# A change to a kernel

A Trainium2 kernel in raw Bass. Each change is traced through the code before it is run; then its result is given, and at the end why.

## The inputs

From the reference program:

~~~python
kernel_name = 'mk_metaformer_d4_conv_nhwc384_r4_c60a18'
~~~

The reference program's inputs, by name, type and shape:

~~~text
x: float32 [16, 16, 16, 96]
L0_conv_Wqkv: float32 [96, 288]
L0_conv_bqkv: float32 [288]
L0_conv_Wm: float32 [96, 96]
L0_conv_bm: float32 [96]
L0_conv_rel_table: float32 [49, 3]
L0_ffn_W1: float32 [384, 96]
L0_ffn_b1: float32 [384]
L0_ffn_W2: float32 [96, 384]
L0_ffn_b2: float32 [96]
L1_conv_w_qkv: float32 [96, 288]
L1_conv_w_out: float32 [96, 96]
L1_conv_b_out: float32 [96]
L1_ffn_gate_w: float32 [96, 4]
L1_ffn_gate_b: float32 [4]
L1_ffn_w1: float32 [4, 96, 384]
L1_ffn_b1: float32 [4, 384]
L1_ffn_w2: float32 [4, 384, 96]
L1_ffn_b2: float32 [4, 96]
L2_conv_w_pw1: float32 [96, 192]
L2_conv_star_scale: float32 [1]
L2_conv_star_bias: float32 [1]
L2_conv_w1: float32 [2, 8, 24, 24]
L2_conv_b1: float32 [2, 8, 24]
L2_conv_w2: float32 [2, 8, 24, 24]
L2_conv_b2: float32 [2, 8, 24]
L2_conv_w_pw2: float32 [192, 96]
L2_ffn_gate_w: float32 [96, 4]
L2_ffn_gate_b: float32 [4]
L2_ffn_w1: float32 [4, 96, 384]
L2_ffn_b1: float32 [4, 384]
L2_ffn_w2: float32 [4, 384, 96]
L2_ffn_b2: float32 [4, 96]
L3_conv_pwconv1_w: float32 [96, 192]
L3_conv_act1_scale: float32 [1]
L3_conv_act1_bias: float32 [1]
L3_conv_fc1_w: float32 [96, 24]
L3_conv_mlp_scale: float32 [1]
L3_conv_mlp_bias: float32 [1]
L3_conv_fc2_w: float32 [24, 768]
L3_conv_complex_weights: float32 [14, 8, 4, 2]
L3_conv_pwconv2_w: float32 [192, 96]
L3_ffn_gate_w: float32 [96, 4]
L3_ffn_gate_b: float32 [4]
L3_ffn_w1: float32 [4, 96, 384]
L3_ffn_b1: float32 [4, 384]
L3_ffn_w2: float32 [4, 384, 96]
L3_ffn_b2: float32 [4, 96]
~~~

## The kernel

This version passes the check below. Parts that the changes do not touch are left out, as marked.

~~~python
import numpy as np
import concourse.bass as bass
from concourse import mybir
from contextlib import ExitStack
F32 = mybir.dt.float32
F32R = mybir.dt.float32r
ALU = mybir.AluOpType
ACT = mybir.ActivationFunctionType
AX = mybir.AxisListType
P = 128
IMGS, HW, C = 16, 16, 96
TOK = IMGS * HW * HW
TILES = TOK // P
GT = 4
GROUPS = TILES // GT
GTOK = GT * P
HEADS, DH = 3, 32
QSCALE = DH ** -0.5
HID, EXP = 384, 4
CH = HID // P
CK = EXP * CH
MED = 192
WF = HW // 2 + 1
FR = HW * WF
NF = 4
BIG = 1e30
LAMBDA = 0.01
QB, QEPS = 128.0, 1e-5
QCLIP = float(np.float32(QB - QEPS))
FT = 6
FG = 5
EULER = float(np.e)
EPS_C, EPS_T = 1e-6, 1e-5
def ds(start, n):
    return bass.ds(start, n)
def program(nc, a, out):
    ctx = ExitStack()
    with ctx:
        def sb(name, shape, dt=F32):
            return ctx.enter_context(nc.sbuf_tensor(name, shape, dt))
        def sem(name):
            return ctx.enter_context(nc.semaphore(name))
        PS = ctx.enter_context(nc.psum_tensor("PS", [P, 8, 512], F32))
        def bank(i, n=512, rows=P):
            return PS[0:rows, i, 0:n]
        TB = bank(7, 512, C)
        X = sb("X", [P, TILES * C])
# ... lines 48 to 58 left out
        XN = sb("XN", [P, GT, C])
        XH = [sb(f"XH{i}", [P, GTOK], F32R) for i in range(2)]
        XL = [sb(f"XL{i}", [P, GTOK], F32R) for i in range(2)]
# ... lines 62 to 65 left out
        WM = [sb(f"WM{i}", [C + 1, C]) for i in range(2)]
        rel = sb("rel", [49, HEADS])
        BI = sb("BI", [P, HEADS, 32])
# ... lines 69 to 71 left out
        V = sb("V", [P, GT, C])
        SC = sb("SC", [P, HEADS, GT, 64])
        mx = sb("mx", [P, HEADS * GT])
        PF = sb("PF", [P, HEADS, GT, P])
        PT = sb("PT", [P, HEADS, GTOK])
        sm = sb("sm", [P, HEADS * GT])
        rc = sb("rc", [P, HEADS * GT])
        OT = sb("OT", [C + 1, GTOK])
# ... lines 80 to 92 left out
        FH = sb("FH", [P, FT * P], F32R)
        FL = sb("FL", [P, FT * P], F32R)
# ... lines 95 to 106 left out
        GW = [sb(f"GW{i}", [P, 2 * EXP], F32R) for i in range(3)]
        gs = sb("gs", [P, GT, 2 * EXP])
        B2 = [sb(f"B2_{i}", [P, EXP, C]) for i in range(3)]
        GB = PF[:].rearrange("p h t j -> p (h t j)")[:, 0:GT * EXP * C].rearrange("p (t e c) -> p t e c", t=GT, e=EXP)
        H = [sb(f"H{i}", [P, CK, GTOK]) for i in range(2)]
# ... lines 112 to 117 left out
        rk = sb("rk", [P, GT, EXP])
        me = sb("me", [P, GT, EXP])
        s1 = sb("s1", [P, GT])
        s0 = sb("s0", [P, GT])
        G = sb("G", [P, GT, EXP])
        FDFT = sb("FDFT", [P, 2, 2 * FR])
        GDFT = sb("GDFT", [C, 3, HW * HW])
        PWr = [sb(f"PWr{i}", [C, w]) for i, w in enumerate((2 * P, MED))]
        PWh = [sb(f"PWh{i}", [C, w], F32R) for i, w in enumerate((2 * P, MED))]
        PWl = [sb(f"PWl{i}", [C, w], F32R) for i, w in enumerate((2 * P, MED))]
        PO = [sb(f"PO{i}", [k, 2, C]) for i, k in enumerate((P, C))]
        SBc = [sb(f"SBc{i}", [P, 2]) for i in range(2)]
        BL, BK, BR = 8, 24, 32
        BW = [sb(f"BW{i}", [P, BL // 2, P]) for i in range(2)]
        BB = [sb(f"BB{i}", [P, BL // 2]) for i in range(2)]
        hflat = [H[i][:, :, :].rearrange("p a b -> p (a b)") for i in range(2)]
        WID = (2 * P, MED)
        R, HH = ([hflat[0][:, o:o + GT * w].rearrange("p (t m) -> p t m", t=GT) for w in WID] for o in (0, 1024))
        XP = [hflat[0][:, o:o + 1152].rearrange("p (q i f) -> p q i f", q=4, i=2) for o in (2048, 3200)]
        O1 = hflat[0][:, 4352:4352 + 1152].rearrange("p (q n) -> p q n", q=4)
        Z = hflat[1][:, 4608:4608 + 1152].rearrange("p (q n) -> p q n", q=4)
        CL = hflat[1][:, 0:1152].rearrange("p (q n) -> p q n", q=4)
        ZX = hflat[1][:, 1152:2304].rearrange("p (q n) -> p q n", q=4)
        XF = [hflat[0][0:C, o:o + 1152].rearrange("p (c r i f) -> p c r i f", c=2, r=2, i=2) for o in (2048, 3200)]
        OU = [hflat[1][0:k, 2304:2304 + 1152].rearrange("p (c i n) -> p c i n", c=2, i=2) for k in (P, C)]
        PSs = hflat[1][0:C, 3456:3456 + 576].rearrange("p (i n) -> p i n", i=2)
        PA = [hflat[1][:, o:o + HEADS * GTOK].rearrange("p (h t) -> p h t", h=HEADS) for o in (3072, 4608)]
        kT = hflat[0][:, 4608:4608 + HEADS * GTOK].rearrange("p (h t) -> p h t", h=HEADS)
        Y1 = [hflat[1][:, o:o + CH * FT * P].rearrange("p (c n) -> p c n", c=CH) for o in (0, CH * FT * P)]
        FX = hflat[0][:, CH * FT * P:CH * FT * P + FT * C].rearrange("p (t c) -> p t c", t=FT)
        FT_BANKS = (slice(0, 2), slice(5, 7))
        YH = hflat[0][:, 0:CH * FT * P].rearrange("p (c n) -> p c n", c=CH)
        EH = hflat[0][0:49, 0:16 * P].rearrange("p (j n) -> p j n", j=16)
        cwx = sb("cwx", [112, 2 * NF])
        RB = sb("RB", [112, FR])
        CW = sb("CW", [NF, 3 * FR])
        CWS = sb("CWS", [P, 3 * FR], F32R)
# ... lines 155 to 167 left out
        RT = [sb(f"RT{i}", [P, 4, C], F32R) for i in range(2)]
        MA = hflat[1][0:C, 0:1152].rearrange("p (q r n) -> p q r n", q=4, r=2)
        MB = hflat[1][0:C, 1152:2304].rearrange("p (q r n) -> p q r n", q=4, r=2)
        xin, x_first, watt, wffn, wmoe, wfft = (sem(n) for n in ("xin", "x_first", "watt", "wffn", "wmoe", "wfft"))
# ... lines 172 to 186 left out
        up_pe, gelu_a, dn_pe, gate_v, gexp_p, comb_v = (
            sem(n) for n in ("up_pe", "gelu_a", "dn_pe", "gate_v", "gexp_p", "comb_v"))
        part_v = sem("part_v")
        h_pe, r_a, sq_a, h_v, dft_pe, xf_a, m1_pe, o1_a, m2_pe, z_a = (
            sem(n) for n in ("h_pe", "r_a", "sq_a", "h_v", "dft_pe", "xf_a", "m1_pe", "o1_a", "m2_pe", "z_a"))
        c_v, zx_p, o_v, pp_pe, ps_a, id_pe = (sem(n) for n in ("c_v", "zx_p", "o_v", "pp_pe", "ps_a", "id_pe"))
        cw_pe, cw_a, w_pe, prod_v, y_p, pool_v, f1_pe, rt_a, rt_v, f2_pe, rt_pe, rt_x, le_a = (
            sem(n) for n in ("cw_pe", "cw_a", "w_pe", "prod_v", "y_p", "pool_v", "f1_pe", "rt_a", "rt_v", "f2_pe",
                             "rt_pe", "rt_x", "le_a"))
        cw_v, rt_h, sq_v = sem("cw_v"), sem("rt_h"), sem("sq_v")
        stored, rt_m, gb_p = (sem(n) for n in ("stored", "rt_m", "gb_p"))
        block = ctx.enter_context(nc.Block())
        EW, MW = (4, 14, 18), 8
        NGV = 13
        AB = 8
        NWFFT = 4 + 2 + 4 + 5 + 2 * (8 + 4) + 5
        BY_IMAGE = (0, 2, 1, 3)
        DB, PB, IB = ((3, 5, 4, 6), (6, 5, 4, 0)), ((0, 1), (2, 1)), (2, 3)
        def xt(g, t):
            return X[:, ds(g * (GT * C) + t * C, C)]
        def xg(g):
            return X[:, ds(g * (GT * C), GT * C)]
        def walk(eng, body, first, lo, hi, last):
            for g in range(first, lo):
                body(g, g % 2)
            with eng.Fori(0, (hi + 1 - lo) // 2) as pair:
                body(2 * pair + lo, lo % 2)
                body(2 * pair + (lo + 1), 1 - lo % 2)
            for g in range(hi + 1, last + 1):
                body(g, g % 2)
        def has(g, n, least=0, most=GROUPS - 1):
            return not isinstance(g, int) or least <= g + n <= most
        def after(eng, s, value):
            if not (isinstance(value, int) and value <= 0):
                eng.wait_ge(s, value)
        def attention_walk(eng, body):
            walk(eng, body, -2, 1, 4, GROUPS - 1)
        def moe_walk(eng, body):
            walk(eng, body, -1, 1, 4, GROUPS - 1)
        def mixer_walk(eng, body):
            walk(eng, body, -1, 1, 4, GROUPS - 1)
        PREPS = {0: 7, 2: 9, 3: 9, 4: 9, 5: 9, 6: 9, 7: 7}
        EPS = {0: EPS_C, 2: EPS_C, 3: EPS_T, 4: EPS_C, 5: EPS_T, 6: EPS_C, 7: EPS_T}
        def eps_of(phase, n):
            return EPS[phase + 1] if isinstance(n, int) and n >= GROUPS else EPS[phase]
        @block.sync
        def _(sp):
            with nc.allow_non_contiguous_dma(reason="small weights"):
# ... lines 235 to 243 left out
                for i, nm in enumerate(("L1_ffn", "L2_ffn", "L3_ffn")):
# ... lines 245 to 248 left out
                    if i > 0:
                        continue
                    for x, nx in enumerate(("L1_ffn", "L2_ffn", "L3_ffn")):
                        sp.dma_start(GWr[x][0:C, :], a[nx + "_gate_w"]).then_inc(wmoe, 16)
                        sp.dma_start(GWr[x][C:C + 1, :], a[nx + "_gate_b"].rearrange("(a n) -> a n", a=1)).then_inc(wmoe, 16)
                        sp.dma_start(B2[x][:].rearrange("p e d -> p (e d)"),
                                     a[nx + "_b2"].rearrange("e d -> (e d)").partition_broadcast(P))\
                            .then_inc(wmoe, 16)
                        sp.dma_start(M2[x][:], a[nx + "_w2"].rearrange("e (c p) d -> p (e c) d", p=P)).then_inc(wmoe, 16)
                    sp.dma_start(tie[:], a["k_tie"]).then_inc(wfft, 16)
                    sp.dma_start(FDFT[:], a["k_dft"]).then_inc(wfft, 16)
                    sp.dma_start(GDFT[:], a["k_idft"]).then_inc(wfft, 16)
                    sp.dma_start(RB[:], a["k_bicubic"]).then_inc(wfft, 16)
                    sp.wait_ge(ms_p, 5)
                    for l, (w, nc_) in enumerate((("w_pw1", "L2_conv"), ("pwconv1_w", "L3_conv"))):
                        w2 = a["L2_conv_w_pw2" if l == 0 else "L3_conv_pwconv2_w"]
                        if l == 0:
                            sp.dma_start(PWr[l][:].rearrange("i (b k) -> i b k", b=BL)[:, :, 0:BK],
                                         a[f"{nc_}_{w}"].rearrange("i (b k) -> i b k", b=BL)).then_inc(wfft, 16)
                            for b in range(4):
                                sp.dma_start(PO[l][b * BR:b * BR + BK, :, :],
                                             w2.rearrange("(c b k) o -> b k c o", c=2, b=4)[b]).then_inc(wfft, 16)
                        else:
                            sp.dma_start(PWr[l][:], a[f"{nc_}_{w}"]).then_inc(wfft, 16)
                            sp.dma_start(PO[l][:], w2.rearrange("(k p) c -> p k c", p=C)).then_inc(wfft, 16)
                        sc, bi = ("star_scale", "star_bias") if l == 0 else ("act1_scale", "act1_bias")
                        sp.dma_start(SBc[l][:, 0:1], a[f"{nc_}_{sc}"].partition_broadcast(P)).then_inc(wfft, 16)
                        sp.dma_start(SBc[l][:, 1:2], a[f"{nc_}_{bi}"].partition_broadcast(P)).then_inc(wfft, 16)
                    for l in range(2):
                        w, b = a[f"L2_conv_w{l + 1}"], a[f"L2_conv_b{l + 1}"]
                        for k in range(2):
                            for r in range(2):
                                for o in range(2):
                                    rows, cols = (slice(64 * x + BR * k, 64 * x + BR * k + BK) for x in (r, o))
                                    sp.dma_start(BW[l][rows, :, cols],
                                                 w[int(r != o)].rearrange("(q k) i o -> k i q o", k=2)[k]).then_inc(wfft, 16)
                                sp.dma_start(BB[l][64 * r + BR * k:64 * r + BR * k + BK, :],
                                             b[r].rearrange("(q k) i -> k i q", k=2)[k]).then_inc(wfft, 16)
                    sp.dma_start(cwx[:], a["L3_conv_complex_weights"].rearrange("h w f r -> (h w) (f r)")).then_inc(wfft, 16)
                    sp.dma_start(fc1[:], a["L3_conv_fc1_w"]).then_inc(wfft, 16)
                    sp.dma_start(fc2[:], a["L3_conv_fc2_w"]).then_inc(wfft, 16)
                    sp.dma_start(msb[:, 0:1], a["L3_conv_mlp_scale"].partition_broadcast(24)).then_inc(wfft, 16)
                    sp.dma_start(msb[:, 1:2], a["L3_conv_mlp_bias"].partition_broadcast(24)).then_inc(wfft, 16)
            for g in range(GROUPS):
                sp.wait_ge(xu[7], g + 1)
                sp.dma_start(out[g * GTOK:(g + 1) * GTOK, :].rearrange("(i p) c -> p i c", p=P),
                             X[:, g * GT * C:(g + 1) * GT * C].rearrange("p (i c) -> p i c", c=C)).then_inc(stored, 16)
            sp.wait_ge(stored, 16 * GROUPS)
        @block.gpsimd
        def _(pool):
# ... lines 299 to 303 left out
                def rows(v):
                    return v[:, 0:n].unsqueeze(2).to_broadcast([P, n, C])
# ... lines 306 to 324 left out
            def prep(phase, k, n):
                x = xg(n - GROUPS if isinstance(n, int) and n >= GROUPS else n)
                normalise(8 * k + n, eps_of(phase, n), GT, st_v, ag_p, x, XN[:], tp_pe, xn_p)
            def attention(phase, k):
                def body(g, p):
                    if has(g, 3, 2, PREPS[phase]):
                        prep(phase, k, g + 3)
                attention_walk(pool, body)
            def moe(phase, k, e):
                def body(g, p):
                    if has(g, 0):
                        pool.wait_ge(gate_v, NGV * (8 * e + g) + 4)
                        pool.tensor_tensor(ex[:, :, :].rearrange("p t e -> p (t e)"), euler[:],
                                           dl[:, :, :].rearrange("p t e -> p (t e)"), ALU.pow).then_inc(gexp_p, 1)
                    if has(g, 2, 2, PREPS[phase]):
                        prep(phase, k, g + 2)
                    if has(g, 0):
                        b, n = 8 * e + g, 3 * (8 * e + g)
                        pool.wait_ge(gate_v, NGV * b + NGV)
                        pool.tensor_tensor(GB, G[:].unsqueeze(3).to_broadcast([P, GT, EXP, C]),
                                           B2[e][:].unsqueeze(1).to_broadcast([P, GT, EXP, C]), ALU.mult).then_inc(gb_p, 1)
                        pool.wait_ge(gb_p, n + 1)
                        pool.tensor_tensor(GB[:, :, 0:2, :], GB[:, :, 0:2, :], GB[:, :, 2:4, :], ALU.add).then_inc(gb_p, 1)
                        pool.wait_ge(gb_p, n + 2)
                        pool.tensor_tensor(GB[:, :, 0, :], GB[:, :, 0, :], GB[:, :, 1, :], ALU.add).then_inc(gb_p, 1)
                        pool.wait_ge(gb_p, n + 3)
                        pool.wait_ge(comb_v, 4 * b + 4)
                        x = xg(g).rearrange("p (t c) -> p t c", t=GT)
                        pool.tensor_tensor(x, x, GB[:, :, 0, :], ALU.add).then_inc(xu[phase], 1)
                moe_walk(pool, body)
            def mixer2(g, p):
                if has(g, 0):
                    for j in range(4):
                        pool.wait_ge(z_a, 4 * g + j + 1)
                        after(pool, o_v, 4 * g)
                        pool.tensor_tensor(ZX[:, j, :], Z[:, j, :], XP[p][:, j, :, :].rearrange("p i f -> p (i f)"), ALU.add)\
                            .then_inc(zx_p, 1)
                if has(g, 3, 2, PREPS[4]):
                    prep(4, 3, g + 3)
            def mixer3(g, p):
                if has(g, 0):
                    for n, j in enumerate(BY_IMAGE):
                        pool.wait_ge(prod_v, 3 * (4 * g + n) + 3)
                        pool.wait_ge(pp_pe, 16 + 2 * g)
                        pool.tensor_tensor(OU[1][:, j // 2, j % 2, :], MA[:, j, :, :].rearrange("p r n -> p (r n)"),
                                           MB[:, j, :, :].rearrange("p r n -> p (r n)"), ALU.add).then_inc(y_p, 1)
                if has(g, 3, 2, PREPS[6]):
                    prep(6, 5, g + 3)
            prep(0, 0, 0)
            prep(0, 0, 1)
            for i in range(2):
                ins = pool.memset(PA[i], 0.0)
            ins.then_inc(ms_p, 1)
            for i in range(2):
                pool.memset(BW[i][:], 0.0)
                pool.memset(BB[i][:], 0.0)
            pool.memset(PO[0][:], 0.0)
            pool.memset(PWr[0][:], 0.0).then_inc(ms_p, 1)
            pool.memset(PF[:], 0.0).then_inc(ms_p, 1)
            attention(0, 0)
            for q in range(FG):
                normalise(q, EPS_T, FT, fst_v, fag_p, X[:, q * FT * C:(q + 1) * FT * C], FX, ft_pe, fxn_p)
            prep(2, 1, 0)
            prep(2, 1, 1)
            attention(2, 1)
            pool.wait_ge(wmoe, 16 * 12)
            moe(3, 2, 0)
            mixer_walk(pool, mixer2)
            moe(5, 4, 1)
            mixer_walk(pool, mixer3)
            moe(7, 6, 2)
        @block.scalar
        def _(act):
            with nc.allow_non_contiguous_dma(reason="small weights"):
                act.dma_start(ident[:], a["k_ident"]).then_inc(watt, 16)
                act.dma_start(raw[0:C, 0:3 * C], a["L0_conv_Wqkv"]).then_inc(watt, 16)
# ... lines 401 to 411 left out
            def prep_hi(m, p):
                act.wait_ge(tp_pe, m + 1)
                after(act, xt_used, m - 1)
                act.activation(XH[p][0:C, :], TB, ACT.Copy).then_inc(hi_a, 1)
            def ffn_hi(q):
                act.wait_ge(ft_pe, q + 1)
                act.activation(FH[0:C, :].rearrange("p (u n) -> p u n", u=2), PS[0:C, FT_BANKS[min(q, 1)], 0:3 * P], ACT.Copy)\
                   .then_inc(fh_a, 1)
            def attention(phase, ka):
                bs = 32 if ka == 0 else 64
                def body(g, p):
                    n, m = 8 * ka + g, 8 * ka + g
                    if ka == 0 and isinstance(g, int) and g == GROUPS - 1:
                        ffn_hi(0)
                    if has(g, 1) and ka == 1:
                        act.wait_ge(s_pe, n + 2)
                        after(act, nrm_v, n + 1)
                        rows = slice(0, bs)
                        S = PS[rows, 3:6, :].rearrange("p h (t j) -> p h t j", t=GT)[:, :, :, rows]
                        act.activation(SC[rows, :, :, 0:bs], S, ACT.Copy).then_inc(sc_a, 1)
                    if has(g, 0) and ka == 1:
                        after(act, pv_pe, n)
                        for h in range(2):
                            act.wait_ge(ptp_pe, 3 * g + h + 1)
                            act.activation(PT[:, h, :], bank(h), ACT.Copy).then_inc(pt_a, 1)
                    if has(g, 1) and ka == 1:
                        act.wait_ge(sub_v, n + 2)
                        act.activation(SC[:, :, :, 0:bs], SC[:, :, :, 0:bs], ACT.Exp).then_inc(exp_a, 1)
                    if has(g, 0):
                        act.wait_ge(pv_pe, n + 1)
                        after(act, wo_pe, n)
                        act.activation(OT[0:C, :], bank(6, 512, C), ACT.Copy).then_inc(ot_a, 1)
                    if has(g, 2):
                        act.wait_ge(q_pe, n + 3)
                        after(act, s_pe, n + 2)
                        act.activation(qT[0:C, :], bank(0, 512, C), ACT.Copy, scale=QSCALE).then_inc(q_a, 1)
                        act.wait_ge(k_pe, n + 3)
                        for h in range(HEADS):
                            rows = slice(h * DH, (h + 1) * DH)
                            ins = act.activation(kT[rows, h, :], PS[rows, 1, :], ACT.Copy)
                        ins.then_inc(k_a, 1)
                    if has(g, 1) and ka == 0:
                        act.wait_ge(sub_v, n + 2)
                        act.activation(SC[:, :, :, 0:bs], SC[:, :, :, 0:bs], ACT.Exp).then_inc(exp_a, 1)
                    if has(g, 1):
                        act.wait_ge(xt_used, m + 2)
                        act.activation(V[:].rearrange("p t c -> p (t c)"), bank(2, GT * C), ACT.Copy).then_inc(v_a, 1)
                    if has(g, 3, 2, PREPS[phase]):
                        prep_hi(m + 3, 1 - p)
                attention_walk(act, body)
# ... lines 462 to 482 left out
            def moe(phase, k, e):
                def gelus(b, p, lo, hi):
                    for c in range(lo, hi):
                        act.wait_ge(up_pe, CK * b + c + 1)
                        after(act, dn_pe, 4 * b - 4)
                        act.activation(H[p][:, c, :], bank(c % 4), ACT.Gelu).then_inc(gelu_a, 1)
                def body(g, p):
                    if has(g, 1):
                        gelus(8 * e + g + 1, 1 - p, 0, 9)
                    if has(g, 2, 2, PREPS[phase]):
                        prep_hi(8 * k + g + 2, p)
                    if has(g, 1):
                        gelus(8 * e + g + 1, 1 - p, 9, 12)
                moe_walk(act, body)
# ... lines 497 to 509 left out
            def mix_spectrum(kc, g, p):
                s = 8 * kc + g + 1
                for n, j in enumerate(BY_IMAGE):
# ... lines 513 to 524 left out
                    else:
                        act.activation(XF[1 - p][:, c, :, i, :],
                                       bank(DB[kc][j], 2 * FR, C).rearrange("p (r f) -> p r f", r=2), ACT.Copy).then_inc(xf_a, 1)
            def mix_out(kc, g):
                s = 8 * kc + g
                for i in range(2):
                    act.wait_ge(pp_pe, 2 * s + i + 1)
                    after(act, id_pe, s)
                    act.activation(PSs[:, i, :], bank(PB[kc][i], 3 * C, C), ACT.Copy).then_inc(ps_a, 1)
            def mixer2(g, p):
                if has(g, 0):
                    for j in range(4):
                        act.wait_ge(m1_pe, 4 * g + j + 1)
                        after(act, m2_pe, 4 * g)
                        act.activation(O1[:, j, :], bank(j, 2 * FR), ACT.Relu, bias=BB[0][:, j:j + 1]).then_inc(o1_a, 1)
                if has(g, 1):
                    mix_relu(0, 3, g)
                if has(g, 0):
                    for j in range(4):
                        act.wait_ge(m2_pe, 4 * g + j + 1)
                        after(act, o_v, 4 * g)
                        act.activation(Z[:, j, :], bank((6, 0, 1, 2)[j], 2 * FR), ACT.Identity, bias=BB[1][:, j:j + 1])\
                           .then_inc(z_a, 1)
                if has(g, 1):
                    mix_spectrum(0, g, p)
                if has(g, 2, 2, PREPS[4]):
                    prep_hi(24 + g + 2, p)
                if has(g, 0):
                    mix_out(0, g)
# ... lines 554 to 556 left out
            def routing_relu(i):
                act.wait_ge(f1_pe, i + 1)
                act.activation(hr[:], TB[0:24, 0:2], ACT.Relu, scale=1.0 / (HW * HW)).then_inc(rt_a, 1)
                act.wait_ge(rt_a, 2 * i + 1)
                act.activation(hq[:], hr[:], ACT.Square).then_inc(rt_a, 1)
            def routing_exp(i):
                act.wait_ge(rt_v, 5 * i + 3)
                act.activation(le[:], lg[:], ACT.Exp).then_inc(le_a, 1)
            def routing_hi(i, p):
                act.wait_ge(rt_pe, i + 1)
                after(act, w_pe, 4 * (i - 1))
                for row in (0, 64):
                    ins = act.activation(RT[p][row:row + NF, :, :].rearrange("p q c -> p (q c)"),
                                         TB[0:NF, 128:128 + 4 * C], ACT.Copy)
                ins.then_inc(rt_h, 1)
# ... lines 572 to 596 left out
        def _(dve):
# ... lines 598 to 600 left out
            def halves(hi, lo, src, count):
                dve.tensor_copy(hi, src).then_inc(split_v, 1)
                dve.wait_ge(split_v, count + 1)
                dve.tensor_tensor(lo, src, hi.bitcast(F32), ALU.subtract).then_inc(split_v, 1)
            def prep_stats(m, n, prev, this):
                if isinstance(n, int) and n >= GROUPS:
                    dve.wait_ge(this, n - GROUPS + 1)
                    n = n - GROUPS
                elif isinstance(prev, tuple):
                    dve.wait_ge(*prev)
                else:
                    dve.wait_ge(prev, n + 1)
                after(dve, xn_p, m)
                for t in range(GT):
                    ins = dve.bn_stats(stats[:, t, :], xt(n, t))
                ins.then_inc(st_v, 1)
            def prep_lo(m, p, pool=None):
                dve.wait_ge(hi_a, m + 1)
                dve.tensor_tensor(XL[p][0:C, :], TB, XH[p][0:C, :].bitcast(F32), ALU.subtract).then_inc(lo_v, 1)
                if pool is not None:
                    after(dve, f1_pe, pool - 1)
                    dve.tensor_reduce(pl[:, p, :], TB.rearrange("p (i n) -> p i n", i=2), AX.X, ALU.add).then_inc(pool_v, 1)
            def x6(q):
                return X[:, q * FT * C:(q + 1) * FT * C].rearrange("p (t c) -> p t c", t=FT)
            def ffn_stats(q):
                after(dve, fxn_p, q)
                for t in range(FT):
                    ins = dve.bn_stats(stats[:, t, :], x6(q)[:, t, :])
                ins.then_inc(fst_v, 1)
            def ffn_lo(q):
                dve.wait_ge(fh_a, q + 1)
                dve.tensor_tensor(FL[0:C, :].rearrange("p (u n) -> p u n", u=2), PS[0:C, FT_BANKS[min(q, 1)], 0:3 * P],
                                  FH[0:C, :].bitcast(F32).rearrange("p (u n) -> p u n", u=2), ALU.subtract)\
                   .then_inc(fl_v, 1)
            def attention(phase, ka, prev):
# ... lines 636 to 638 left out
                def body(g, p):
# ... lines 640 to 643 left out
                    if has(g, 1) and ka == 0:
                        dve.wait_ge(s_pe, n + 2)
                        after(dve, tr_v, g + 1)
                        for q in range(P // bs):
                            rows = slice(q * bs, (q + 1) * bs)
                            S = PS[rows, 3:6, :].rearrange("p h (t j) -> p h t j", t=GT)[:, :, :, rows]
# ... lines 650 to 652 left out
                    if has(g, 1) and ka == 1:
# ... lines 654 to 656 left out
                        S = PS[rows, 3:6, :].rearrange("p h (t j) -> p h t j", t=GT)[:, :, :, rows]
# ... lines 658 to 770 left out
            def expert_weights(i):
                if i == 0:
                    dve.wait_ge(wmoe, 16 * 12)
                dve.wait_ge(wm_s, 32 * (i + 1))
                halves(M1h[i][:], M1l[i][:], raw[:], EW[i])
                halves(GW[i][:, 0:EXP], GW[i][:, EXP:], GWr[i][:], EW[i] + 2)
            def mixer_weights():
                for i in range(2):
                    dve.memset(RT[i][:].rearrange("p q c -> p (q c)").bitcast(F32), 0.0)
                dve.memset(CWS[:].bitcast(F32), 0.0)
                dve.wait_ge(wfft, 16 * NWFFT)
                for i in range(2):
                    halves(PWh[i][:], PWl[i][:], PWr[i][:], MW + 3 * i)
                    dve.tensor_scalar(BW[i][64:P, :, 0:64], BW[i][64:P, :, 0:64], -1.0, None, ALU.mult).then_inc(split_v, 1)
            dve.wait_ge(ms_p, 4)
            attention(0, 0, (xin, 16 * 3))
            dve.wait_ge(xu[0], GROUPS)
            dve.wait_ge(ms_p, 6)
            def second_scale(r):
                dve.wait_ge(g2_pe, 2 * r + 2)
                dve.tensor_scalar(qe[:, 1:2], PS[:, 7, 384:385], QEPS, None, ALU.add).then_inc(qs2_v, 1)
                dve.wait_ge(qs2_v, 3 * r + 1)
                dve.reciprocal(qr[:, 1:2], qe[:, 1:2])
                dve.tensor_scalar(ql[:, 1, 0:1], qe[:, 1:2], QCLIP / QB, None, ALU.mult)
                dve.tensor_scalar(ql[:, 1, 1:2], qe[:, 1:2], -QCLIP / QB, None, ALU.mult).then_inc(qs2_v, 1)
                dve.wait_ge(qs2_v, 3 * r + 2)
                dve.tensor_scalar(qs[:, 1:2], qr[:, 1:2], QB, None, ALU.mult).then_inc(qs2_v, 1)
# ... lines 798 to 851 left out
            def gating_head(b, m):
                dve.wait_ge(xt_used, m + 1)
                dve.tensor_copy(gs[:].rearrange("p t e -> p (t e)"), bank(6, GT * 2 * EXP)).then_inc(gate_v, 1)
                dve.wait_ge(gate_v, NGV * b + 1)
                sc = gs[:, :, 0:EXP]
                dve.tensor_tensor(sc, sc, gs[:, :, EXP:], ALU.add).then_inc(gate_v, 1)
                dve.wait_ge(gate_v, NGV * b + 2)
                dve.tensor_reduce(smx[:], sc, AX.X, ALU.max).then_inc(gate_v, 1)
                dve.wait_ge(gate_v, NGV * b + 3)
                dve.tensor_tensor(dl[:], sc, smx[:].unsqueeze(2).to_broadcast([P, GT, EXP]), ALU.subtract).then_inc(gate_v, 1)
# ... lines 862 to 887 left out
            def combine(b, g, t):
                dve.wait_ge(dn_pe, 4 * b + t + 1)
                for e in range(EXP):
                    if e > 0:
                        dve.wait_ge(part_v, 3 * (4 * b + t) + e)
                    ins = dve.scalar_tensor_tensor(xt(g, t), bank(4 + t % 2)[:, e * C:(e + 1) * C], G[:, t, e:e + 1],
                                                   xt(g, t), ALU.mult, ALU.add)
                    if e < EXP - 1:
                        ins.then_inc(part_v, 1)
                ins.then_inc(comb_v, 1)
            def moe(phase, k, e, pool_next=False):
                def body(g, p):
                    b, m = 8 * e + g, 8 * k + g
                    prep = has(g, 2, 2, PREPS[phase])
                    if has(g, 0):
                        gating_head(b, m)
                    if prep:
                        prep_stats(m + 2, g + 2, xu[phase - 1], xu[phase])
                    if has(g, 0):
                        gating_tail(b)
                    if has(g, 0):
                        for t in range(2):
                            combine(b, g, t)
                    if prep:
                        prep_lo(m + 2, p, g + 2 - GROUPS if pool_next and isinstance(g, int) and g + 2 >= GROUPS else None)
                    if has(g, 0):
                        for t in range(2, 4):
                            combine(b, g, t)
                moe_walk(dve, body)
# ... lines 917 to 930 left out
            def mix_x(kc, g, upd):
                dve.wait_ge(id_pe, 8 * kc + g + 1)
                dve.tensor_tensor(xg(g), xg(g), bank(IB[kc], GT * C), ALU.add).then_inc(upd, 1)
            def mixer2(g, p):
                m = 24 + g
                prep = has(g, 2, 2, PREPS[4])
                if has(g, 1):
                    mix_h(0, g)
                if has(g, 0):
                    after(dve, pp_pe, 2 * g)
                    for j in range(4):
                        c, h = j // 2, j % 2
                        dve.wait_ge(z_a, 4 * g + j + 1)
                        dve.tensor_scalar(CL[:, j, :], Z[:, j, :], LAMBDA, -LAMBDA, ALU.min, ALU.max).then_inc(c_v, 1)
                        dve.wait_ge(c_v, 4 * g + j + 1)
                        dve.wait_ge(zx_p, 4 * g + j + 1)
                        for r in range(2):
                            ins = dve.tensor_tensor(OU[0][64 * h:64 * h + 64, c, :, r * FR:(r + 1) * FR],
                                                    ZX[64 * r:64 * r + 64, j, :].rearrange("p (i f) -> p i f", i=2),
                                                    CL[64 * r:64 * r + 64, j, :].rearrange("p (i f) -> p i f", i=2), ALU.subtract)
                        ins.then_inc(o_v, 1)
                if prep:
                    prep_lo(m + 2, p)
                if has(g, 3, 2, PREPS[4]):
                    prep_stats(m + 3, g + 3, xu[3], xu[4])
                if has(g, 0):
                    mix_x(0, g, xu[4])
                if isinstance(g, int) and g == 5:
                    expert_weights(2)
            mixer_walk(dve, mixer2)
            moe(5, 4, 1, pool_next=True)
            def routing(i):
                dve.wait_ge(rt_a, 2 * i + 2)
                dve.tensor_scalar(hh[:], hq[:], msb[:, 0:1], msb[:, 1:2], ALU.mult, ALU.add).then_inc(rt_v, 1)
                dve.wait_ge(f2_pe, i + 1)
                L = TB[:, 16:16 + 4 * NF].rearrange("p (f c i) -> p f c i", f=NF, c=2)
                dve.tensor_reduce(lmx[:], L.rearrange("p f c i -> p c i f"), AX.X, ALU.max).then_inc(rt_v, 1)
                dve.wait_ge(rt_v, 5 * i + 2)
                dve.tensor_tensor(lg[:], L, lmx[:].unsqueeze(1).to_broadcast([C, NF, 2, 2]), ALU.subtract).then_inc(rt_v, 1)
                dve.wait_ge(le_a, i + 1)
                dve.tensor_reduce(lsum[:], le[:].rearrange("p f c i -> p c i f"), AX.X, ALU.add).then_inc(rt_v, 1)
                dve.wait_ge(rt_v, 5 * i + 4)
                dve.reciprocal(lrc[:], lsum[:]).then_inc(rt_v, 1)
                dve.wait_ge(rt_v, 5 * i + 5)
                after(dve, rt_pe, i)
                dve.tensor_tensor(RTm[:].rearrange("p c i f -> p f c i"), le[:],
                                  lrc[:].unsqueeze(1).to_broadcast([C, NF, 2, 2]), ALU.mult).then_inc(rt_m, 1)
            def routing_out(i, p):
                dve.wait_ge(rt_h, i + 1)
                dve.tensor_tensor(RT[p][32:32 + NF, :, :].rearrange("p q c -> p (q c)"), TB[0:NF, 128:128 + 4 * C],
                                  RT[p][0:NF, :, :].rearrange("p q c -> p (q c)").bitcast(F32), ALU.subtract).then_inc(rt_x, 1)
# ... lines 982 to 990 left out
            def mixer3(g, p):
                m = 40 + g
                prep = has(g, 2, 2, PREPS[6])
                def lo_and_sums():
                    prep_lo(m + 2, p, g + 2 if has(g, 2, 2) else None)
                if has(g, 1):
                    mix_h(1, g)
                if has(g, 0):
                    for n, j in enumerate(BY_IMAGE):
# ... lines 1000 to 1002 left out
                        W = bank(j, 3 * FR, C).rearrange("p (r f) -> p r f", r=3)
# ... lines 1004 to 1014 left out
                if has(g, 2, 2):
                    routing(g + 2)
                if has(g, 0):
                    mix_x(1, g, xu[6])
                if has(g, 2, 2):
                    routing_out(g + 2, p)
            mixer_walk(dve, mixer3)
            moe(7, 6, 2)
        @block.tensor
        def _(pe):
            def three(o, wh, wl, xh, xl):
                pe.matmul(o, wh, xh, start=True, stop=False)
                pe.matmul(o, wh, xl, start=False, stop=False)
                return pe.matmul(o, wl, xh, start=False, stop=True)
            def prep_turn(m, windows=False, extra=None):
                pe.wait_ge(xn_p, m + 1)
                after(pe, lo_v, m)
                if extra:
                    after(pe, *extra)
                for t in range(GT):
                    o = TB[:, t * P:(t + 1) * P]
                    if windows:
                        o = o.rearrange("p (h r c) -> p r h c", h=2, r=8)
                    ins = pe.transpose(o, XN[:, t, :], ident[:])
                ins.then_inc(tp_pe, 1)
            def weight_sums():
                pe.wait_ge(wt_v, 3)
                pe.matmul(PS[:, 3, 0:FG], onesf[0:C, :], gsum[0:C, 0:FG], start=True, stop=True)
                pe.matmul(PS[:, 4, 0:FG], onesf[:], gsum2[:, 0:FG], start=True, stop=True).then_inc(wt_pe, 1)
                pe.wait_ge(wt_v, 5)
            def ffn_turn(q):
                pe.wait_ge(fxn_p, q + 1)
                after(pe, fl_v, q)
                for t in range(FT):
                    ins = pe.transpose(PS[0:C, FT_BANKS[min(q, 1)].start + t // 3, (t % 3) * P:(t % 3 + 1) * P], FX[:, t, :], ident[:])
                ins.then_inc(ft_pe, 1)
            def attention(phase, ka):
                wh, wl = WAh[ka], WAl[ka]
                def body(g, p):
                    n, m = 8 * ka + g, 8 * ka + g
                    more = has(g, 1)
                    if ka == 0 and isinstance(g, int) and g == GROUPS - 1:
                        pe.wait_ge(q_a, GROUPS)
                        pe.wait_ge(k_a, GROUPS)
                        ffn_turn(0)
                    if has(g, 0):
# ... lines 1061 to 1134 left out
            pe.wait_ge(wt_v, 7)
            pe.wait_ge(xu[0], GROUPS)
            def down(lo, hi):
                for t in range(lo, hi):
                    for c in range(CH):
                        ins = pe.matmul(PS[:, 3 + t // 3, (t % 3) * C:(t % 3 + 1) * C], YH[:, c, t * P:(t + 1) * P],
                                        W2B[:, c, :], start=c == 0, stop=c == CH - 1)
                return ins
            def second_max(r):
                pe.wait_ge(gm2_v, 2 * r + 1)
                pe.wait_ge(qs1_v, 3 * min(r + 1, FG - 1) + 1)
                pe.transpose(PS[0:1, 7, 256:256 + P], am1[:, 1:2], ident[:]).then_inc(g2_pe, 1)
            def second_scale(r):
                pe.wait_ge(gm2_v, 2 * r + 2)
                pe.matmul(PS[:, 7, 384:385], onesf[0:1, :], gmx[:, 1:2], start=True, stop=True).then_inc(g2_pe, 1)
# ... lines 1150 to 1184 left out
            def moe(phase, k, e, busy):
                def up(b, p, lo, hi):
                    for c in range(lo, hi):
                        if isinstance(b, int) and b == 8 * e and c == busy:
                            pe.wait_ge(xu[phase - 1], GROUPS)
                        after(pe, gelu_a, CK * b + c - 3)
                        cs = slice(c * P, (c + 1) * P)
                        three(bank(c % 4), M1h[e][:, cs], M1l[e][:, cs], XH[p][:], XL[p][:]).then_inc(up_pe, 1)
                def gate(b, p):
                    after(pe, gate_v, NGV * b - NGV + 1)
                    for t in range(GT):
                        ts, o = slice(t * P, (t + 1) * P), 2 * t * EXP
                        pe.matmul(PS[:, 6, o:o + 2 * EXP], XH[p][:, ts], GW[e][:], start=True, stop=False)
                        ins = pe.matmul(PS[:, 6, o:o + EXP], XL[p][:, ts], GW[e][:, 0:EXP], start=False, stop=True)
                    ins.then_inc(xt_used, 1)
                def down(b, g, p, t):
                    Y = bank(4 + t % 2, EXP * C)
                    if t == 0:
                        pe.wait_ge(gelu_a, CK * b + CK)
                    after(pe, comb_v, 4 * b + t - 1)
                    for x in range(EXP):
                        for c in range(CH):
                            j = x * CH + c
                            ins = pe.matmul(Y[:, x * C:(x + 1) * C], H[p][:, j, t * P:(t + 1) * P], M2[e][:, j, :],
                                            start=c == 0, stop=c == CH - 1)
                    ins.then_inc(dn_pe, 1)
                def body(g, p):
                    b, m = 8 * e + g, 8 * k + g
                    if has(g, 1):
                        pe.wait_ge(lo_v, m + 2)
                    for t in range(GT):
                        if has(g, 1):
                            up(b + 1, 1 - p, 3 * t, 3 * t + 3)
                        if has(g, 0):
                            down(b, g, p, t)
                        if t == 1 and has(g, 2, 2, PREPS[phase]):
                            prep_turn(m + 2)
                    if has(g, 1):
                        if isinstance(g, int) and g == -1:
                            pe.wait_ge(xu[phase - 1], GROUPS)
                        gate(b + 1, 1 - p)
                moe_walk(pe, body)
            pe.wait_ge(split_v, 8)
            moe(3, 2, 0, 6)
            def mix_h(kc, k, g, p):
                m = 8 * k + g
                pe.wait_ge(lo_v, m + 2)
                for t in range(GT):
                    ts = slice(t * P, (t + 1) * P)
                    ins = three(PS[:, 4 + t // 2, (t % 2) * WID[kc]:(t % 2 + 1) * WID[kc]], XH[1 - p][0:C, ts], XL[1 - p][0:C, ts],
                                PWh[kc][:], PWl[kc][:])
                    if t == 1:
                        ins.then_inc(h_pe, 1)
                ins.then_inc(xt_used, 1)
            def mix_dft(kc, g):
                s = 8 * kc + g + 1
                for j in BY_IMAGE:
# ... lines 1242 to 1247 left out
                    for kk in range(2):
                        w = WID[kc] // 2
                        ins = pe.matmul(bank(DB[kc][j], 2 * FR, w), HH[kc][:, 2 * i + kk, c * w:(c + 1) * w], FDFT[:, kk, :],
                                        start=kk == 0, stop=kk == 1)
                    ins.then_inc(dft_pe, 1)
            def mix_channels(kc, g):
                for i in range(2):
                    if kc == 1:
                        pe.wait_ge(y_p, 4 * g + 2 * i + 2)
                    for n in range(3):
                        for c in range(2):
                            ins = pe.matmul(PS[0:C, PB[kc][i], n * C:(n + 1) * C], OU[kc][:, c, i, n * C:(n + 1) * C],
                                            PO[kc][:, c, :], start=c == 0, stop=c == 1)
                    ins.then_inc(pp_pe, 1)
            def mix_tokens(kc, g):
                s = 8 * kc + g
                for i in range(2):
                    pe.wait_ge(ps_a, 2 * s + i + 1)
                    for kk in range(2):
                        t = 2 * i + kk
                        for n in range(3):
                            ins = pe.matmul(PS[:, IB[kc], t * C:(t + 1) * C], GDFT[:, n, kk * P:(kk + 1) * P],
                                            PSs[:, i, n * C:(n + 1) * C], start=n == 0, stop=n == 2)
                ins.then_inc(id_pe, 1)
            def block_mlp(w, src, banks, done, g=0):
                for j in range(4):
                    if banks[j] == IB[0] and w == 0:
                        after(pe, xu[4], g)
                    pe.matmul(bank(banks[j], 2 * FR), BW[w][:, j, :], src[:, j], start=True, stop=True).then_inc(done, 1)
            def mixer2(g, p):
                if has(g, 0):
                    pe.wait_ge(xf_a, 4 * g + 4)
                    block_mlp(0, XP[p].rearrange("p q i f -> p q (i f)"), (0, 1, 2, 3), m1_pe, g)
                if has(g, 1):
                    mix_h(0, 3, g, p)
                if has(g, 0):
                    pe.wait_ge(o1_a, 4 * g + 4)
                    block_mlp(1, O1, (6, 0, 1, 2), m2_pe)
                if has(g, 1):
                    mix_dft(0, g)
                if has(g, 2, 2, PREPS[4]):
                    prep_turn(24 + g + 2)
                if has(g, 0):
                    pe.wait_ge(o_v, 4 * g + 4)
                    mix_channels(0, g)
                    mix_tokens(0, g)
            pe.wait_ge(xu[3], GROUPS)
            pe.wait_ge(split_v, 14)
            mixer_walk(pe, mixer2)
            pe.wait_ge(split_v, 18)
            moe(5, 4, 1, IB[0])
            pe.wait_ge(xu[5], GROUPS)
            cwv = cwx[:].rearrange("p (f r) -> p f r", r=2)
            for j in range(3):
                pe.matmul(bank(j, FR, NF), cwv[:, :, min(j, 1)], RB[:], start=True, stop=True).then_inc(cw_pe, 1)
            def route_in(i, p):
                pe.wait_ge(pool_v, i + 1)
                pe.matmul(TB[0:24, 0:2], fc1[:], pl[:, p, :], start=True, stop=True).then_inc(f1_pe, 1)
            def route_logits(i):
                pe.wait_ge(rt_v, 5 * i + 1)
                for f in range(NF):
                    for c in range(2):
                        n = 16 + (f * 2 + c) * 2
                        w = f * MED + c * C
                        ins = pe.matmul(TB[:, n:n + 2], fc2[:, w:w + C], hh[:], start=True, stop=True)
                ins.then_inc(f2_pe, 1)
            def route_turn(i):
                pe.wait_ge(rt_m, i + 1)
                for q in range(4):
                    ins = pe.transpose(TB[0:NF, 128 + q * C:128 + (q + 1) * C], RTm[:, q // 2, q % 2, :], ident[0:C, 0:C])
                ins.then_inc(rt_pe, 1)
# ... lines 1319 to 1324 left out
            def mixer3(g, p):
# ... lines 1326 to 1329 left out
                if has(g, 0):
                    pe.wait_ge(rt_x, g + 1)
                    pe.wait_ge(xf_a, 32 + 4 * g + 4)
                    for j in BY_IMAGE:
                        if j == 2:
                            after(pe, ps_a, 16 + 2 * g)
                        if j == 3:
                            after(pe, xu[6], g)
                        pe.matmul(bank(j, 3 * FR, C), RT[p][:, j, :], CWS[:], start=True, stop=True).then_inc(w_pe, 1)
                if has(g, 2, 2, PREPS[6]):
                    prep_turn(40 + g + 2, False, (rt_x, g + 2 if has(g, 2, 2, 8) else GROUPS))
# ... lines 1341 to 1359 left out
    same = ((i[:, None] % 32) // 16 == col[None, :] // 16).astype(np.float64)
# ... lines 1361 to 1391 left out
def kernel(**inputs):
    import concourse.bacc as bacc
    from concourse.bass_utils import run_bass_kernel_spmd
    nc = bacc.Bacc("TRN2", target_bir_lowering=False, num_devices=1)
    arrays = {n: np.ascontiguousarray(v) for n, v in inputs.items()}
    arrays["x"] = arrays["x"].reshape(TOK, C)
    arrays.update(shape_constants())
    aps = {n: nc.dram_tensor(n, v.shape, mybir.dt.from_np(v.dtype), kind="ExternalInput").ap() for n, v in arrays.items()}
    out = nc.dram_tensor("out", (TOK, C), F32, kind="ExternalOutput").ap()
    program(nc, aps, out)
    r = run_bass_kernel_spmd(nc, [arrays], core_ids=[0])
    return r.results[0]["out"].reshape(IMGS, HW, HW, C)
~~~

## The check

Each version is built for the chip and then run in the instruction-level simulator with its race detector on. The run must end, and the outputs must be finite and agree with the reference within bounds. A version can fail by a data race, a semaphore race, a deadlock, NaN or inf, wrong values, a read of memory that it has not written, or a refusal by the build. The simulator fills memory that was never written with NaN and refuses most reads of bytes that still belong to an earlier tile.

## Change 1, to the kernel above

~~~diff
--- before.py
+++ after.py
@@ -121,11 +121,11 @@
         s0 = sb("s0", [P, GT])
         G = sb("G", [P, GT, EXP])
         FDFT = sb("FDFT", [P, 2, 2 * FR])
-        GDFT = sb("GDFT", [C, 3, HW * HW])
+        GDFT = sb("GDFT", [P, 3, HW * HW])
         PWr = [sb(f"PWr{i}", [C, w]) for i, w in enumerate((2 * P, MED))]
         PWh = [sb(f"PWh{i}", [C, w], F32R) for i, w in enumerate((2 * P, MED))]
         PWl = [sb(f"PWl{i}", [C, w], F32R) for i, w in enumerate((2 * P, MED))]
-        PO = [sb(f"PO{i}", [k, 2, C]) for i, k in enumerate((P, C))]
+        PO = [sb(f"PO{i}", [P, 2, C]) for i in range(2)]
         SBc = [sb(f"SBc{i}", [P, 2]) for i in range(2)]
         BL, BK, BR = 8, 24, 32
         BW = [sb(f"BW{i}", [P, BL // 2, P]) for i in range(2)]
@@ -139,8 +139,8 @@
         CL = hflat[1][:, 0:1152].rearrange("p (q n) -> p q n", q=4)
         ZX = hflat[1][:, 1152:2304].rearrange("p (q n) -> p q n", q=4)
         XF = [hflat[0][0:C, o:o + 1152].rearrange("p (c r i f) -> p c r i f", c=2, r=2, i=2) for o in (2048, 3200)]
-        OU = [hflat[1][0:k, 2304:2304 + 1152].rearrange("p (c i n) -> p c i n", c=2, i=2) for k in (P, C)]
-        PSs = hflat[1][0:C, 3456:3456 + 576].rearrange("p (i n) -> p i n", i=2)
+        OU = hflat[1][:, 2304:2304 + 1152].rearrange("p (c i n) -> p c i n", c=2, i=2)
+        PSs = hflat[1][:, 3456:3456 + 576].rearrange("p (i n) -> p i n", i=2)
         PA = [hflat[1][:, o:o + HEADS * GTOK].rearrange("p (h t) -> p h t", h=HEADS) for o in (3072, 4608)]
         kT = hflat[0][:, 4608:4608 + HEADS * GTOK].rearrange("p (h t) -> p h t", h=HEADS)
         Y1 = [hflat[1][:, o:o + CH * FT * P].rearrange("p (c n) -> p c n", c=CH) for o in (0, CH * FT * P)]
@@ -194,7 +194,7 @@
             sem(n) for n in ("cw_pe", "cw_a", "w_pe", "prod_v", "y_p", "pool_v", "f1_pe", "rt_a", "rt_v", "f2_pe",
                              "rt_pe", "rt_x", "le_a"))
         cw_v, rt_h, sq_v = sem("cw_v"), sem("rt_h"), sem("sq_v")
-        stored, rt_m, gb_p = (sem(n) for n in ("stored", "rt_m", "gb_p"))
+        stored, rt_m, gb_p, pad_v = (sem(n) for n in ("stored", "rt_m", "gb_p", "pad_v"))
         block = ctx.enter_context(nc.Block())
         EW, MW = (4, 14, 18), 8
         NGV = 13
@@ -257,7 +257,7 @@
                         sp.dma_start(M2[x][:], a[nx + "_w2"].rearrange("e (c p) d -> p (e c) d", p=P)).then_inc(wmoe, 16)
                     sp.dma_start(tie[:], a["k_tie"]).then_inc(wfft, 16)
                     sp.dma_start(FDFT[:], a["k_dft"]).then_inc(wfft, 16)
-                    sp.dma_start(GDFT[:], a["k_idft"]).then_inc(wfft, 16)
+                    sp.dma_start(GDFT[0:C], a["k_idft"]).then_inc(wfft, 16)
                     sp.dma_start(RB[:], a["k_bicubic"]).then_inc(wfft, 16)
                     sp.wait_ge(ms_p, 5)
                     for l, (w, nc_) in enumerate((("w_pw1", "L2_conv"), ("pwconv1_w", "L3_conv"))):
@@ -270,7 +270,7 @@
                                              w2.rearrange("(c b k) o -> b k c o", c=2, b=4)[b]).then_inc(wfft, 16)
                         else:
                             sp.dma_start(PWr[l][:], a[f"{nc_}_{w}"]).then_inc(wfft, 16)
-                            sp.dma_start(PO[l][:], w2.rearrange("(k p) c -> p k c", p=C)).then_inc(wfft, 16)
+                            sp.dma_start(PO[l][0:C], w2.rearrange("(k p) c -> p k c", p=C)).then_inc(wfft, 16)
                         sc, bi = ("star_scale", "star_bias") if l == 0 else ("act1_scale", "act1_bias")
                         sp.dma_start(SBc[l][:, 0:1], a[f"{nc_}_{sc}"].partition_broadcast(P)).then_inc(wfft, 16)
                         sp.dma_start(SBc[l][:, 1:2], a[f"{nc_}_{bi}"].partition_broadcast(P)).then_inc(wfft, 16)
@@ -366,7 +366,7 @@
                     for n, j in enumerate(BY_IMAGE):
                         pool.wait_ge(prod_v, 3 * (4 * g + n) + 3)
                         pool.wait_ge(pp_pe, 16 + 2 * g)
-                        pool.tensor_tensor(OU[1][:, j // 2, j % 2, :], MA[:, j, :, :].rearrange("p r n -> p (r n)"),
+                        pool.tensor_tensor(OU[0:C, j // 2, j % 2, :], MA[:, j, :, :].rearrange("p r n -> p (r n)"),
                                            MB[:, j, :, :].rearrange("p r n -> p (r n)"), ALU.add).then_inc(y_p, 1)
                 if has(g, 3, 2, PREPS[6]):
                     prep(6, 5, g + 3)
@@ -530,7 +530,7 @@
                 for i in range(2):
                     act.wait_ge(pp_pe, 2 * s + i + 1)
                     after(act, id_pe, s)
-                    act.activation(PSs[:, i, :], bank(PB[kc][i], 3 * C, C), ACT.Copy).then_inc(ps_a, 1)
+                    act.activation(PSs[0:C, i, :], bank(PB[kc][i], 3 * C, C), ACT.Copy).then_inc(ps_a, 1)
             def mixer2(g, p):
                 if has(g, 0):
                     for j in range(4):
@@ -774,7 +774,14 @@
                 dve.wait_ge(wm_s, 32 * (i + 1))
                 halves(M1h[i][:], M1l[i][:], raw[:], EW[i])
                 halves(GW[i][:, 0:EXP], GW[i][:, EXP:], GWr[i][:], EW[i] + 2)
+            def zero_rows(e, buffers):
+                dve.wait_ge(dn_pe, 4 * GROUPS * (e + 1))
+                for b in buffers:
+                    ins = dve.memset(b[C:P], 0.0)
+                ins.then_inc(pad_v, 1)
             def mixer_weights():
+                dve.memset(PO[1][C:P], 0.0)
+                dve.memset(GDFT[C:P], 0.0)
                 for i in range(2):
                     dve.memset(RT[i][:].rearrange("p q c -> p (q c)").bitcast(F32), 0.0)
                 dve.memset(CWS[:].bitcast(F32), 0.0)
@@ -945,7 +952,7 @@
                         dve.wait_ge(c_v, 4 * g + j + 1)
                         dve.wait_ge(zx_p, 4 * g + j + 1)
                         for r in range(2):
-                            ins = dve.tensor_tensor(OU[0][64 * h:64 * h + 64, c, :, r * FR:(r + 1) * FR],
+                            ins = dve.tensor_tensor(OU[64 * h:64 * h + 64, c, :, r * FR:(r + 1) * FR],
                                                     ZX[64 * r:64 * r + 64, j, :].rearrange("p (i f) -> p i f", i=2),
                                                     CL[64 * r:64 * r + 64, j, :].rearrange("p (i f) -> p i f", i=2), ALU.subtract)
                         ins.then_inc(o_v, 1)
@@ -957,6 +964,7 @@
                     mix_x(0, g, xu[4])
                 if isinstance(g, int) and g == 5:
                     expert_weights(2)
+            zero_rows(0, [PSs])
             mixer_walk(dve, mixer2)
             moe(5, 4, 1, pool_next=True)
             def routing(i):
@@ -1018,6 +1026,7 @@
                     mix_x(1, g, xu[6])
                 if has(g, 2, 2):
                     routing_out(g + 2, p)
+            zero_rows(1, [OU, PSs])
             mixer_walk(dve, mixer3)
             moe(7, 6, 2)
         @block.tensor
@@ -1251,12 +1260,14 @@
                                         start=kk == 0, stop=kk == 1)
                     ins.then_inc(dft_pe, 1)
             def mix_channels(kc, g):
+                if isinstance(g, int) and g == 0:
+                    pe.wait_ge(pad_v, kc + 1)
                 for i in range(2):
                     if kc == 1:
                         pe.wait_ge(y_p, 4 * g + 2 * i + 2)
                     for n in range(3):
                         for c in range(2):
-                            ins = pe.matmul(PS[0:C, PB[kc][i], n * C:(n + 1) * C], OU[kc][:, c, i, n * C:(n + 1) * C],
+                            ins = pe.matmul(PS[0:C, PB[kc][i], n * C:(n + 1) * C], OU[:, c, i, n * C:(n + 1) * C],
                                             PO[kc][:, c, :], start=c == 0, stop=c == 1)
                     ins.then_inc(pp_pe, 1)
             def mix_tokens(kc, g):
~~~

### Trace

1. The hunks.
- `GDFT` goes from C rows to P rows, and both `PO` tensors become `[P, 2, C]`.
- `OU` becomes one full-height view of `hflat[1]` columns 2304 to 3456. `PSs` becomes full height at 3456 to 4032.
- A new semaphore `pad_v` is added.
- The DMAs into `GDFT` and `PO[1]` are restricted to `[0:C]`.
- The Pool write goes to `OU[0:C, ...]`, the ScalarE write to `PSs[0:C, ...]`, and the DVE write to `OU[64 * h:...]`.
- New `zero_rows` memsets `b[C:P]` after a `dn_pe` wait. `mixer_weights` gains two memsets.
- `zero_rows(0, [PSs])` comes before DVE's mixer2, and `zero_rows(1, [OU, PSs])` before its mixer3.
- `mix_channels` gains a `pad_v` wait and reads `OU[:, ...]`. `mix_tokens` is textually the same, but its operands are now 128 rows.

2. Space. Does 128 rows cost more SBUF? An allocation reserves its bytes on all partitions whatever its row count, so `GDFT` still takes 3*256*4 = 3072 bytes per partition and `PO[1]` still takes 768. `OU` and `PSs` are views. Growth is zero. One more semaphore is added; the printed list is below the 256 on the core, of which some are reserved, though some names are left out.

3. Operand legality. `b[C:P]` is partitions 96 to 127, which starts on a quadrant and has 32 rows. The `OU` slice is 32 x 2 x 2 x 288, since 1152/4 = 288, and the `PSs` slice is 32 x 2 x 288. Partition selection stays in dim 0. The matmuls contract K = 128 on both sides: `OU[:, c, i, n*C:(n+1)*C]` is 128 x 96 against `PO[kc][:, c, :]` at 128 x 96. `GDFT[:, n, kk*P:(kk+1)*P]` is 128 x 128 against `PSs[:, i, ...]` at 128 x 96. Outputs keep their shapes and banks. All operands are F32 on both sides, as declared. The DMA `GDFT[0:C]` has 96 rows, as the whole old tensor had.

4. Who writes each padded byte of the constants before its first read? `PO[0]` is zeroed whole by `pool.memset(PO[0][:], 0.0)` and then loaded in 24-row blocks, as before. `PO[1][96:128]` and `GDFT[96:128]` are written by DVE at the head of `mixer_weights`. The DMAs cover rows 0 to 95, so the rows are disjoint and need no order.
PE reads them after `pe.wait_ge(split_v, 14)`. The increments in `mixer_weights` start from MW = 8: two in `halves` make 10, `tensor_scalar` makes 11, and the second trip makes 14. So value 14 requires DVE instructions that stand after the memsets. ScalarE/VectorE queues are strict FIFO and a VectorE op starts after its predecessor's drain, so the last instruction's increment covers the unsignalled memsets. The call site of `mixer_weights` is in left-out lines, but value 14 fixes it before PE's mixer2.

5. DMA data for rows 0 to 95: DVE waits `wfft, 16 * NWFFT`. No DMA was added or removed, so that sum is unchanged, and PE inherits the wait through `split_v`.

6. Is the `dn_pe` target right? `down` increments once per t, four per group, over eight groups. For e = 0 that is 32 = `4 * GROUPS * 1`; for e = 1 it is 64. On DVE, `zero_rows(0)` stands after moe 0, whose last `combine` has already waited `dn_pe` for 4*7+3+1 = 32. `zero_rows(1)` stands after moe 1, whose last combine waited 4*15+4 = 64. Both waits are met on arrival, so no cycle can form there.

7. Does the memset race with H[1] contents? PE's `down` reads of H[1] are complete at the counted value. ScalarE's Gelu writes to H[1] are ordered as well: PE waits `gelu_a, CK * b + CK` before its first down, and `dn_pe` follows. For e = 0 the last H[1] group is b = 7, and for e = 1 it is b = 15. DVE is therefore ordered after both the writers and the readers.

8. Can something overwrite the zeros during mixer2? H[i] is 12*512 = 6144 words. In `hflat[1]`, `CL` is 0:1152, `ZX` 1152:2304, `OU` 2304:3456, `PSs` 3456:4032 and `Z` 4608:5760. None of these except `PSs` reaches 3456:4032. `R`, `HH`, `XP`, `XF` and `O1` are all in `hflat[0]`. ScalarE writes only `PSs[0:C]`. `PA` at 3072 overlaps, but it belongs to attention, which ends before moe 0. Zeros at rows 96 to 127 stay through all eight groups.
`OU` in mixer2: h = 0 writes rows 0 to 63 and h = 1 writes 64 to 127, for c 0 and 1 and r 0 and 1, so all 128 rows are fresh after `o_v` 4g+4. Omitting `OU` from `zero_rows(0)` leaves nothing unwritten.

9. During mixer3, rows 96 to 127 of `OU` held moe 1 Gelu data until `zero_rows(1)` clears both ranges. Pool writes `OU[0:C]`. `MA` and `MB` are rows 0:C at 0:2304. ScalarE writes rows 0:C of `PSs`. Is a Pool or ScalarE write concurrent with the memset a problem? The rows are disjoint, 0 to 95 against 96 to 127, so no byte is shared. Parts of mixer3, mix_spectrum and mix_relu are left out, but the printed views name no other region of 2304:4032.

10. The `pad_v` wait. `mixer_walk` runs g = -1 and 0 as Python ints, then a loop of (4+1-1)//2 = 2 pairs for 1 to 4, then 5, 6 and 7. At g = 0 the test `isinstance(g, int) and g == 0` is true once. It waits for 1 with kc = 0 and 2 with kc = 1. DVE increments once per `zero_rows`, on the last memset, so `OU` and `PSs` are both covered by value 2. Middle trip g = 3 and last trip g = 7 need no wait, since nothing rewrites the rows. Could the second increment disturb the first wait? Both come from DVE in order, and the waits are monotone ge tests.

11. Deadlock question: PE in mixer2 g = 0 waits `pad_v` 1. DVE gives it before any mixer2 instruction, needing only `dn_pe` 32, which PE produced earlier in its own queue. For mixer3 the need is 64, also earlier on PE. `mix_tokens` follows `mix_channels` in the printed mixer2. The mixer3 call is in left-out lines; its waits on `ps_a`, produced after `pp_pe`, force `mix_channels` ahead of `mix_tokens`.

12. New PE reads of rows 96 to 127 against later writers. After mixer2 the first H[1] Gelu is for b = 9 and waits `up_pe`, which PE raises after its mixer2 matmuls; matmuls complete in program order. The same holds for b = 17 after mixer3. Between mixer2's PE reads and `zero_rows(1)`, the wait for `dn_pe` 64 orders them. DVE's rewrite of `OU` rows at g+1 keeps `after(dve, pp_pe, 2 * g)`, and those reads existed before for `OU[0]`.

13. Values: the added products are 0 times 0 in rows 96 to 127 for `mix_tokens` and for kc = 1 `mix_channels`. For kc = 0, `mix_channels` is arithmetically the old one. No NaN source remains once both sides are written.

14. Weighing: no fault is established. The riskiest new access is PE's full-height read of `OU` and `PSs` over old Gelu bytes in mixer3, closed by `pe.wait_ge(pad_v, kc + 1)` after the `dn_pe` 64 wait. What remains open is the left-out mixer3 lines. The forecast is that the version passes.

Verdict before the run: it passes the check (chance of passing: 91 in 100).

### Result

The version passed the check.

## Why change 1 passed

A near version failed with a data race:

~~~text
RaceCondition: Serialization hazard (Pool instruction with Q7 core 6 writing SBUF partitions 96-111 then Pool instruction with Q7 core 0 writing SBUF partitions 96-111): the earlier instruction is Pool instruction #37 and engine Pool is only synchronized with Pool instructions through #29 when the current instruction issues; two Q7 cores both reading, or both writing, the same 16 SBUF partitions at the same time can corrupt data and hang the Pool engine (seen on trn2 hardware). Make the Pool engine wait for the earlier instruction's completion before it issues the current one.
Earlier instruction:
I-190 :  PL Memset out=[dt.float32@PO0_set:[[192, 128], [1, 192]]] mode=Const constant=0 
[cut]
~~~

From that version to this one (the hunks that bear on the fault; 5 others are left out):

~~~diff
--- before.py
+++ after.py
@@ -380,6 +380,4 @@
                 pool.memset(BB[i][:], 0.0)
             pool.memset(PO[0][:], 0.0)
-            pool.memset(PO[1][C:P], 0.0)
-            pool.memset(GDFT[C:P], 0.0)
             pool.memset(PWr[0][:], 0.0).then_inc(ms_p, 1)
             pool.memset(PF[:], 0.0).then_inc(ms_p, 1)
@@ -782,5 +775,12 @@
                 halves(M1h[i][:], M1l[i][:], raw[:], EW[i])
                 halves(GW[i][:, 0:EXP], GW[i][:, EXP:], GWr[i][:], EW[i] + 2)
+            def zero_rows(e, buffers):
+                dve.wait_ge(dn_pe, 4 * GROUPS * (e + 1))
+                for b in buffers:
+                    ins = dve.memset(b[C:P], 0.0)
+                ins.then_inc(pad_v, 1)
             def mixer_weights():
+                dve.memset(PO[1][C:P], 0.0)
+                dve.memset(GDFT[C:P], 0.0)
                 for i in range(2):
                     dve.memset(RT[i][:].rearrange("p q c -> p (q c)").bitcast(F32), 0.0)
~~~

The easiest place to break was the zeroing of rows 96 to 127 of `PO[1]` and `GDFT`. In the near version Pool did it, with `pool.memset(PO[1][C:P], 0.0)` directly after `pool.memset(PO[0][:], 0.0)`.

A Pool compute instruction counts its Q7 cores from the start partition of its operand. The memset of `PO[0]` starts at 0, so core 6 writes partitions 96-111. A memset starting at C = 96 gives those partitions to core 0. The message names exactly these two cores, both writing, and I-190 as the earlier instruction on `PO0_set`. The later one is cut; it is likely the `PO[1]` memset. Pool was synchronised only through #29, while the earlier one is #37. The tensors differ and no byte is shared: the message's rule concerns two cores on the same 16 partitions.

This version issues `dve.memset(PO[1][C:P], 0.0)` and `dve.memset(GDFT[C:P], 0.0)`, and `zero_rows` uses `dve.memset(b[C:P], 0.0)`. VectorE has no Q7 cores. The changed Pool write, `OU[0:C, j // 2, j % 2, :]`, starts at 0, so it keeps the usual map. PE reads the constants after `pe.wait_ge(split_v, 14)` and the padded views after `pe.wait_ge(pad_v, kc + 1)`. The simulator pass says nothing about the chip.

The trace in hindsight. The forecast was right. Steps 4, 8 and 10 decided it: who zeroes each padded row, and which count PE waits for. The trace never asked why the memsets stand on DVE, so it missed the Pool core map that the near version broke; step 3 noted the start at 96 only for legality.

Step 4 is false in "a VectorE op starts after its predecessor's drain": the Trainium skill's VectorE page says an op that is not held starts earlier, and that the DRAIN is no data-visibility fence.

Step 9 is false in "the printed views name no other region of 2304:4032": `PA[0]` covers 3072:4608 and `Y1[1]` covers 2304:4608.

Steps 4, 9 and 11 leaned on left-out lines (the `mixer_weights` call, mixer3). The pass leaves no reported fault there in the simulator.

To carry over. When a change adds a memset of a partition slice such as `[C:P]`, check its engine: on Pool the Q7 cores count from the slice's start, so an unwaited Pool instruction with another start can put two cores on the same 16 partitions, even in different tensors.
